# A change to a kernel

A Trainium2 kernel in raw Bass. Each change is traced through the code before it is run; then its result is given, and at the end why.

## The inputs

From the reference program:

~~~python
kernel_name = 'mk_recurrent_d2_jaxref_r8_4ca49e'
~~~

The reference program's inputs, by name, type and shape:

~~~text
L0_attn_x: float32 [2, 1024, 256]
L0_attn_W_Q: float32 [256, 256]
L0_attn_W_K: float32 [128, 256]
L0_attn_W_V: float32 [128, 256]
L0_attn_W_O: float32 [256, 256]
L0_ffn_lut: float32 [16]
L0_ffn_gate_idx: int32 [688, 256]
L0_ffn_up_idx: int32 [688, 256]
L0_ffn_down_idx: int32 [256, 688]
L1_attn_Wx: float32 [256, 256]
L1_attn_Ww: float32 [256, 256]
L1_attn_bw: float32 [256]
L1_attn_Wk: float32 [256, 256]
L1_attn_Wv: float32 [256, 256]
L1_attn_Wr: float32 [256, 256]
L1_attn_Wout: float32 [256, 256]
L1_attn_gamma: float32 [256]
L1_attn_beta: float32 [256]
L1_ffn_gate_w: float32 [8, 256]
L1_ffn_expert_gate: float32 [8, 176, 256]
L1_ffn_expert_up: float32 [8, 176, 256]
L1_ffn_expert_down: float32 [8, 256, 176]
L1_ffn_shared_gate: float32 [352, 256]
L1_ffn_shared_up: float32 [352, 256]
L1_ffn_shared_down: float32 [256, 352]
~~~

## The kernel

This version passes the check below. Parts that the changes do not touch are left out, as marked.

~~~python
from contextlib import ExitStack
import concourse.bass as bass
from concourse import mybir
F32 = mybir.dt.float32
F32R = mybir.dt.float32r
BF16 = mybir.dt.bfloat16
I32 = mybir.dt.int32
U32 = mybir.dt.uint32
ALU = mybir.AluOpType
ACT = mybir.ActivationFunctionType
AX_X = mybir.AxisListType.X
AX_XY = mybir.AxisListType.XY
P = 128
B, S, E = 2, 1024, 256
T = B * S
NT = T // P
KC = E // P
BLK = 512
NB = T // BLK
TPB = BLK // P
HEADS, G, HD = 16, 2, 16
KV = HEADS // G
HALF = HD // 2
NPART = 2
HI, LO = range(NPART)
Q_SLOTS = (HI, HI, LO)
K_SLOTS = (LO, HI, HI)
NROW = len(Q_SLOTS) * HD
NAUG = NROW + NPART
HEAD_ROWS = 64
NQK = 4
VW = 32
INTER = 688
LUT = 16
NI = (INTER + P - 1) // P
FULL = (NI - 1) * P
REST = INTER - FULL
HALF_P = P // 2
GUW = 2 * FULL + HALF_P + REST
# ... lines 40 to 44 left out
NSC = len(SC)
# ... lines 46 to 49 left out
NTL = (2 * T + NE * (P - 1)) // P
# ... lines 51 to 54 left out
def program(nc, a):
    with ExitStack() as ctx:
        m = Mem()
        off = [16512]
        def at(name, shape, dt, offset):
            return nc.alloc_sbuf_tensor_at(name, shape, dt, offset=offset)
        def sem(name):
            return ctx.enter_context(nc.semaphore(name))
        def front_sem(name):
            m.front.append(nc.alloc_semaphore(name))
            return m.front[-1]
        m.front = []
        m.front_sem = front_sem
        m.at, m.sem = at, sem
        m.psum = ctx.enter_context(nc.psum_tensor("psum", [P, 8, BLK], F32))
        m.bank = [m.psum[:, i, :] for i in range(8)]
# ... lines 71 to 77 left out
        m.ident = at("ident", [P, P], F32, b)
        m.rstd0 = at("rstd", [P, NT], F32, b + 512)
        m.mv = at("mv", [P, NT, 2], F32, b + 640)
        b += 1024
# ... lines 82 to 87 stand in the diff
        m.y_rows = nc.dram_tensor("y_rows", (2 * T + NTL * P, E), F32, kind="Internal").ap()
        m.rec_rows = nc.dram_tensor("rec_rows", (B * KV, G * S), F32, kind="Internal").ap()
        qkv_stage(nc, m, a)
        attention_stage(nc, m, a)
# ... lines 92 to 98 left out
def qkv_stage(nc, m, a):
    at, sem, bank = m.at, m.sem, m.bank
    b = m.l0
    m.VS = at("VS", [P, NT, KV, VW], F32, b); b += NT * KV * VW * 4
    m.wo = at("wo_raw", [P, KC, E], F32, b); b += KC * E * 4
    m.p0 = b
    NQ = E + 2 * P + P
    wraw = at("wqkv_raw", [P, KC, NQ], F32, b); b += KC * NQ * 4
    wh = at("wqkv_h", [P, KC, NQ], F32R, b); b += KC * NQ * 4
    wl = at("wqkv_l", [P, KC, NQ], F32R, b); b += KC * NQ * 4
    cos = at("cos", [P, S], F32, b); b += S * 4
    cosk = at("cosk", [P, S], F32, b); b += S * 4
    sin = at("sin", [P, S], F32, b); b += S * 4
# ... lines 112 to 118 stand in the diff
    shift = at("minus_mean_rstd", [P, NT], F32, b); b += NT * 4
    mhalf = at("minus_half", [P, TPB], F32, b); b += 32
    assert b <= nc.sbuf_usable_end, b
    m.qkv_end = b
    local = m.front_sem
    x_in = [local(f"x_in{g}") for g in range(NB)]
    m.wo_in = sem("wo_in")
    w_in, tab_in, id_in = local("w_in"), local("tab_in"), local("id_in")
    w_ready, stats, var_ready, rstd_ready, shift_ready = (
        local(n) for n in ("w_ready", "stats", "var_ready", "rstd_ready", "shift_ready"))
    const_ready, xn_ready, xt_ps, xt_hi, xt_lo = local("const_ready"), local("xn_ready"), local("xt_ps"), local("xt_hi"), local("xt_lo")
# ... lines 130 to 135 stand in the diff
    m.NLUT = KC * GUW + NI * E
    m.NPIECE = 4
    m.PIECE = m.NLUT // m.NPIECE
# ... lines 139 to 147 stand in the diff
        q = n % NQK
        if n >= NQK:
            queue.wait_ge(m.s_ps, (n - NQK + 1) * (S // P) * (G * S // BLK))
        seq = slice(bb * S, (bb + 1) * S)
        for g in heads:
            rows = slice(g * HEAD_ROWS, g * HEAD_ROWS + NROW)
            queue.dma_start(m.KS[q][rows, :].bitcast(F32),
                            m.k_rows[kv * HD:(kv + 1) * HD, :, seq].rearrange("r s t -> (r s) t")).then_inc(m.qk_in[q], 16)
            queue.dma_start(m.QS[q][rows, :].bitcast(F32),
                            m.q_rows[(kv * G + g) * HALF:(kv * G + g + 1) * HALF, :, :, seq]
                            .rearrange("d u s t -> (d u s) t")).then_inc(m.qk_in[q], 16)
    m.load_qk = load_qk
    wh_ready = sem("wh_ready")
    OUTS = m.OUTS = 3 * NPART
    V_BANK = (0, 1, 2, 3)
    TURN_BANK = (0, 2, 2, 0)
    Q_AT = {HI: slice(0, 2), LO: slice(2, 3)}
    K_AT = {LO: slice(0, 1), HI: slice(1, 3)}
    def block_out(sp, tb):
        cols = slice(tb * BLK, (tb + 1) * BLK)
        for i in range(NPART):
            for u in range(3):
                if i == 0:
                    sp.wait_ge(part_hi, 3 * tb + u + 1)
                else:
                    sp.wait_ge(part_lo, 3 * tb + u + 1)
                if u < 2:
                    dst = m.q_rows[:, u, Q_AT[i], cols]
                else:
# ... lines 177 to 188 stand in the diff
        for i in range(TPB):
            nc.scalar.activation(m.VS[:, tb * TPB + i, :, 0:HD],
                                 bank[V_BANK[tb]][:, i * P:(i + 1) * P].rearrange("p (k d) -> p k d", k=KV),
                                 ACT.Copy).then_inc(v_out, 1)
# ... lines 193 to 199 stand in the diff
        if tb == 0:
            dve.wait_ge(tab_in, 64)
        if tb >= 1:
            dve.wait_ge(rot_ready, 3 * tb)
        dve.wait_ge(q_ps, tb + 1)
        nc.vector.tensor_tensor(prod[:, 0, :], bank[4][:], cos[:, pos], ALU.mult).then_inc(prod_q, 1)
        nc.vector.tensor_tensor(prod[:, 1, :], bank[5][:], sin[:, pos], ALU.mult).then_inc(prod_q, 1)
        nc.vector.tensor_tensor(prod[:, 2, :], bank[5][:], cos[:, pos], ALU.mult).then_inc(prod_q, 1)
        nc.vector.tensor_tensor(prod[:, 3, :], bank[4][:], sin[:, pos], ALU.mult).then_inc(prod_q, 1)
        dve.wait_ge(k_ps, tb + 1)
        nc.vector.tensor_tensor(prod[:, 4, :], bank[6][:], cosk[:, pos], ALU.mult).then_inc(prod_k, 1)
        nc.vector.tensor_tensor(prod[:, 5, :], bank[7][:], sink[:, pos], ALU.mult).then_inc(prod_k, 1)
        if tb >= 1:
            dve.wait_ge(part_lo, 3 * tb)
        dve.wait_ge(prod_q, 4 * tb + 4)
# ... lines 215 to 221 stand in the diff
        for g in range(NB):
            sp.dma_start(m.x[:, g * TPB:(g + 1) * TPB, :],
                         a["x"].rearrange("(n p) f -> p n f", p=P)[:, g * TPB:(g + 1) * TPB, :]).then_inc(x_in[g], 16)
        sp.dma_start(cos[:], a["cos"]).then_inc(tab_in, 16)
# ... lines 226 to 229 left out
        for tb in range(S // BLK):
            block_out(sp, tb)
    def project_scalar(act):
# ... lines 233 to 235 left out
        nc.scalar.activation(wh[:], wraw[:], ACT.Copy).then_inc(wh_ready, 1)
        def take_xt(g):
            for kc in range(KC):
                act.wait_ge(xt_ps, g * KC + kc + 1)
                nc.scalar.activation(m.xTh[:, kc, g * BLK:(g + 1) * BLK], bank[TURN_BANK[g] + kc][:],
                                     ACT.Copy).then_inc(xt_hi, 1)
# ... lines 242 to 254 left out
        scale(3)
        take_v(act, 0)
        cut(act, 0)
        take_xt(2)
# ... lines 259 to 264 stand in the diff
        m.load_qk(act, 0, (1,))
# ... lines 266 to 272 stand in the diff
            pool.wait_ge(var_ready, 2 * (g + 1))
            nc.gpsimd.tensor_tensor(m.rstd0[:, g * TPB:(g + 1) * TPB], ve[:, g * TPB:(g + 1) * TPB], mhalf[:],
                                    ALU.pow).then_inc(rstd_ready, 1)
            pool.wait_ge(rstd_ready, g + 1)
# ... lines 277 to 280 left out
        for i in range(NQK - 1):
            nc.gpsimd.memset(m.KS[i][:].bitcast(F32), 1.0).then_inc(ones_ready, 1)
        inverse(0)
        pool.wait_ge(wh_ready, 1)
        nc.gpsimd.tensor_tensor(wl[:], wraw[:], wh[:], ALU.subtract).then_inc(w_ready, 1)
        inverse(1)
# ... lines 287 to 294 stand in the diff
            for i in range(g * TPB, (g + 1) * TPB):
                nc.vector.bn_stats(st[:, i, :], m.x[:, i, :]).then_inc(stats, 1)
            dve.wait_ge(stats, (2 * g + 1) * TPB)
            for i in range(g * TPB, (g + 1) * TPB):
                nc.vector.bn_aggr(m.mv[:, i, :], st[:, i, :]).then_inc(stats, 1)
# ... lines 300 to 302 left out
            nc.vector.tensor_scalar(ve[:, g * TPB:(g + 1) * TPB], m.mv[:, g * TPB:(g + 1) * TPB, 1], EPS, None,
                                    ALU.add).then_inc(var_ready, 1)
        def low(g):
            for kc in range(KC):
                dve.wait_ge(xt_hi, g * KC + kc + 1)
                cols = slice(g * BLK, (g + 1) * BLK)
                nc.vector.tensor_tensor(m.xTl[:, kc, cols], bank[TURN_BANK[g] + kc][:], m.xTh[:, kc, cols],
                                        ALU.subtract).then_inc(xt_lo, 1)
# ... lines 311 to 322 left out
    def project_tensor(pe):
# ... lines 324 to 335 left out
        def project_qk(tb):
            cols = slice(tb * BLK, (tb + 1) * BLK)
# ... lines 338 to 340 left out
            for j in range(4):
                if tb >= 1 and j == 0:
                    pe.wait_ge(prod_q, 4 * tb)
                if tb >= 1 and j == 2:
                    pe.wait_ge(prod_k, 2 * tb)
# ... lines 346 to 378 left out
        mm = nc.tensor.matmul(out, lh, rh, start=False, stop=stop and i == n - 1)
    return mm
def attention_stage(nc, m, a):
    at, sem, bank = m.at, m.sem, m.bank
    NG = B * KV
    NTT = S // P
    NJ = G * S // BLK
    NST = G * S // P
    b = m.p0
    QS, KS, qk_in, load_qk = m.QS, m.KS, m.qk_in, m.load_qk
    wtmp = at("lut_tmp", [P, 2, m.PIECE], F32, b); b += 2 * m.PIECE * 4
    LAG = 2
    NPT = LAG * NJ + 2
    pt = at("probs_t", [P, NPT, BLK], F32, b); b += NPT * BLK * 4
    m.probs_end = b
    b = m.p0 + 34304
# ... lines 395 to 398 left out
    mx = at("row_max", [P, 2, 32], F32, b); b += 2 * 32 * 4
    mT = at("row_max_t", [P, 32], F32, b); b += 32 * 4
    mres = at("max_res", [P, 1, 32], F32, b); b += 32 * 4
    mpt = at("max_parts", [P, NPART, 32], F32R, b); b += NPART * 32 * 4
    den = at("den", [P, NST], F32, b); b += NST * 4
    rden = at("rden", [P, NST], F32, b); b += NST * 4
# ... lines 405 to 418 stand in the diff
    max_ps, max_done, mt_done, mp_done, mp_out, m_in = (
        m.front_sem(n) for n in ("max_ps", "max_done", "mt_done", "mp_done", "mp_out", "m_in"))
    m.s_ps = sem("s_ps")
    s_ps, p_ready, pv_done, o_done = m.s_ps, sem("p_ready"), sem("pv_done"), sem("o_done")
# ... lines 423 to 435 stand in the diff
        return SP[i % 3]
    def leave(sp, n):
        bb, kv = divmod(n, KV)
        sp.wait_ge(o_done, n + 1)
        ct, r = kv // 4, kv % 4 * G * HD
        sp.dma_start(m.den_rows[n].rearrange("(j s) -> j s", j=NJ),
                     osb[HD:P:32, n % 2, :]).then_inc(den_out, 16)
        for j in range(NJ):
            g, half = divmod(j, NJ // G)
            sp.dma_start(m.ctxT[r + g * HD:r + (g + 1) * HD, ct,
                                bb * S + half * BLK:bb * S + (half + 1) * BLK],
                         osb[32 * j:32 * j + HD, n % 2, :]).then_inc(o_out, 16)
# ... lines 448 to 451 left out
    def spread(sp, n):
        bb, kv = divmod(n, KV)
        r = kv % 4 * G * HD
        sp.wait_ge(rden_ready, n + 1)
        if n >= 1:
            sp.wait_ge(rec_in, 16 * G * n)
# ... lines 458 to 461 left out
        for g in range(G):
            sp.dma_start(rec[r + g * HD:r + (g + 1) * HD, (n // 4) % 2, :],
                         m.rec_rows[n, g * S:(g + 1) * S].rearrange("(o s) -> o s", o=1)
                         .broadcast_to([HD, S])).then_inc(rec_in, 16)
    def normalize(pool, c):
        bb, ct = divmod(c, KC)
        pool.wait_ge(o_out, 16 * NJ * 4 * (c + 1))
        pool.wait_ge(rec_in, 16 * G * 4 * (c + 1))
        v = m.ctxT[:, ct, bb * S:(bb + 1) * S]
        nc.gpsimd.tensor_tensor(v, v, rec[:, c % 2, :], ALU.mult).then_inc(norm_done, 1)
    def take_o(act, n):
        act.wait_ge(pv_done, NTT * NJ * (n + 1))
        if n >= 2:
            act.wait_ge(o_out, 16 * NJ * (n - 1))
            act.wait_ge(den_out, 16 * (n - 1))
        nc.scalar.activation(osb[:, n % 2, :], OB[:], ACT.Copy).then_inc(o_done, 1)
# ... lines 478 to 482 left out
    m.leave, m.spread, m.normalize, m.invert, m.NG = leave, spread, normalize, invert, NG
    m.norm_done = norm_done
    m.f_hi, m.f_lo, m.lut_add, m.wsum = f_hi, f_lo, lut_add, wsum
    def place_max(queue, n):
        queue.wait_ge(mp_done, NPART * (n + 1))
        for q in range(4):
            queue.dma_start(m.m_rows[n].rearrange("i (c q s) -> q c i s", q=4, s=32)[q],
                            mpt[32 * q:32 * q + NST, :, :].bitcast(F32)).then_inc(mp_out, 16)
        queue.wait_ge(mp_out, 64 * (n + 1))
        for g in range(G):
            queue.dma_start(QS[n % NQK][g * HEAD_ROWS + NROW:g * HEAD_ROWS + NAUG, :].bitcast(F32),
                            m.m_rows[n, :, g * S:(g + 1) * S]).then_inc(m_in, 16)
    def attend_sync(sp):
        m.project_sync(sp)
# ... lines 497 to 519 stand in the diff
                spread(sp, n - 1)
    def look_add(pool, k):
        c, v = divmod(k, LUT)
        if v == 0:
            return
        slot = c * (LUT - 1) + v - 1
# ... lines 526 to 540 stand in the diff
        pool.wait_ge(mres_done, n + 1)
        if n >= 1:
            pool.wait_ge(mp_out, 64 * n)
        nc.gpsimd.tensor_copy(mpt[:, 0, :], mres[:, 0, :]).then_inc(mp_done, 1)
        pool.wait_ge(mp_done, NPART * n + 1)
        nc.gpsimd.tensor_tensor(mpt[:, 1, :], mres[:, 0, :], mpt[:, 0, :], ALU.subtract).then_inc(mp_done, 1)
    def attend_gpsimd(pool):
        m.project_gpsimd(pool)
        max_parts(pool, 0)
        for n in range(NG):
            for k in range(4 * n, 4 * n + 4 if n < NG - 2 else LUT * NPIECE if n == NG - 2 else 0):
                look_add(pool, k)
                if n + 1 < NG and k == 4 * n + 1:
                    max_parts(pool, n + 1)
            if n % 4 == 1 and n > 4:
                low_part(pool, n // 4 - 1)
                normalize(pool, n // 4 - 1)
# ... lines 558 to 567 stand in the diff
                    act.wait_ge(m.wo_in, 16)
                    nc.scalar.activation(m.woh[:], m.wo[:], ACT.Copy).then_inc(f_hi, 1)
                else:
                    take_high(act, n // 4 - 1)
            for i in range(NTT * NJ):
                k = n * NTT * NJ + i
                if i == LAG * NJ - 1 and n >= 1:
                    take_o(act, n - 1)
                act.wait_ge(s_ps, k + 1)
                if k >= NPT:
                    act.wait_ge(pv_done, k - NPT + 1)
                if n == NG - 1 and i == NTT * NJ // 2:
# ... lines 580 to 585 stand in the diff
        dve.wait_ge(mx_zero, 1)
        def row_max(n, i):
            k = n * NST + i
            dve.wait_ge(max_ps, k + 1)
# ... lines 590 to 597 stand in the diff
                dve.wait_ge(m.part_lo, 3 * NB)
            if n >= 1:
                dve.wait_ge(mres_done, n)
            nc.vector.transpose(mT[:], mx[:, n % 2, :]).then_inc(mt_done, 1)
        def look_up(k):
            c, v = divmod(k, LUT)
# ... lines 604 to 616 stand in the diff
            if i == NST - 1:
                turn_max(0)
        for n in range(NG):
            for i in range(NST):
                k = (n + 1) * NST + AHEAD + i
                if k < NG * NST:
                    row_max(k // NST, k % NST)
                    if k % NST == NST - 1:
                        turn_max(k // NST)
                if i == 12 and n >= 1:
                    invert(dve, n - 1)
                if n < NG - 2 and i % 4 == 0:
                    look_up(4 * n + i // 4)
                elif n == NG - 2 and i % 2 == 1:
# ... lines 631 to 638 stand in the diff
        def rows(g, n):
            return slice(g * HEAD_ROWS, g * HEAD_ROWS + n)
        def maximum(k, h):
            if k >= NG * NST:
                return
# ... lines 644 to 656 stand in the diff
            k = (n * NTT + t) * NJ + i
# ... lines 658 to 666 stand in the diff
                             QS[n % NQK][rows(g, NAUG), half * BLK:(half + 1) * BLK],
                             start=True, stop=True).then_inc(s_ps, 1)
        def weigh(n, t):
            bb, kv = divmod(n, KV)
            for i in range(NJ):
                k = (n * NTT + t) * NJ + i
# ... lines 673 to 676 left out
                nc.tensor.matmul(OB[32 * j:32 * (j + 1), :], m.VS[:, bb * NTT + t, kv, :], pt[:, k % NPT, :],
                                 start=(t == 0), stop=(t == NTT - 1)).then_inc(pv_done, 1)
        fh = m.fh[:, 0:KC * GUW].rearrange("p (c n) -> p c n", c=KC)
        fl = m.fl[:, 0:KC * GUW].rearrange("p (c n) -> p c n", c=KC)
        first = slice(0, BLK)
        def up_two(j):
            c, r = divmod(j, 6)
            w, r = divmod(r, 3)
            if j == 0:
                pe.wait_ge(f_hi, NPIECE)
                pe.wait_ge(f_lo, NPIECE)
                pe.wait_ge(max_done, NG * NST)
            cols = slice(w * FULL + c * P, w * FULL + (c + 1) * P)
            for i in (2 * r, 2 * r + 1):
                kc, term = divmod(i, 3)
                lhs = fl if term == 0 else fh
                rhs = m.xTl if term == 1 else m.xTh
                mm = nc.tensor.matmul(bank[2 * c + w][:], lhs[:, kc, cols], rhs[:, kc, first],
# ... lines 695 to 701 stand in the diff
            for t in range(NTT):
                k = (n + 1) * NST + AHEAD + G * t
                for h in range(2):
# ... lines 705 to 715 left out
                early = n * NTT + t - (NG * NTT - 6 * NEARLY)
                if early >= 0:
                    up_two(early)
        for t in range(NTT - LAG, NTT):
            weigh(NG - 1, t)
    m.attend_sync, m.attend_gpsimd, m.attend_scalar, m.attend_vector, m.attend_tensor = (
        attend_sync, attend_gpsimd, attend_scalar, attend_vector, attend_tensor)
    m.take_o, m.pv_done, m.PV_ALL = take_o, pv_done, NG * NTT * NJ
def ffn_stage(nc, m, a):
    at, sem, bank = m.at, m.sem, m.bank
# ... lines 726 to 756 left out
    m.st = at("bn_st1", [P, 2, TPB, 6], F32, b); b += 2 * TPB * 24
# ... lines 758 to 773 left out
    NQ = NI + 1
    fh = m.fh[:, 0:KC * GUW].rearrange("p (c n) -> p c n", c=KC)
    fl = m.fl[:, 0:KC * GUW].rearrange("p (c n) -> p c n", c=KC)
# ... lines 777 to 781 left out
    def gate_out(act, tb):
        act.wait_ge(down_done, (tb + 1) * NI)
        if tb >= 1:
            act.wait_ge(gs_done, tb)
        nc.scalar.activation(gate[:], m.psum[:, 4:8, 0:E], ACT.Silu).then_inc(gate_done, 1)
    def add_gated(dve, tb):
# ... lines 788 to 791 left out
        slot = (tb * NQ + NI) % 2 * 2
# ... lines 793 to 796 left out
        nc.vector.tensor_tensor(xt, xt, gs[:], ALU.add).then_inc(x_done, 1)
# ... lines 798 to 801 left out
    def ffn_sync(sp):
# ... lines 803 to 805 left out
        sp.wait_ge(m.f_lo, m.NPIECE + 1)
# ... lines 807 to 816 left out
        sp.dma_start(x_rows[:, :, 0:E], zero[:].unsqueeze(1).broadcast_to([P, NTL, E])).then_inc(zero_out, 16)
# ... lines 818 to 832 left out
    def ffn_scalar(act):
        m.attend_scalar(act)
        def cut_ctx(tb):
            act.wait_ge(m.norm_done, KC * (tb * BLK // S + 1))
            cols = slice(tb * BLK, (tb + 1) * BLK)
            nc.scalar.activation(ch[:, :, cols], m.ctxT[:, :, cols], ACT.Copy).then_inc(ctx_hi, 1)
        for tb in range(NB):
            for c, (i0, n) in enumerate(pieces):
# ... lines 841 to 852 left out
                nc.scalar.activation(hh[up, k % 3, :], hf[up, k % 2, :], ACT.Copy).then_inc(hi_done, 1)
                if c == NI - 1:
                    nc.scalar.activation(hh[0:n, k % 3, :], hf[up, k % 2, :], ACT.Copy).then_inc(rest_done, 1)
                if tb == 0 and c >= NI - NB:
                    cut_ctx(c - NI + NB)
                if tb == 1 and c < 4:
                    if c == 0:
                        act.wait_ge(w_in, 16 * 6)
                        act.wait_ge(m.f_lo, m.NPIECE + 1)
                    nc.scalar.activation(wh[:, 1 + c, :, :] if c < 3 else m.woh1[:], raw[:, 2 + c, :, :],
                                         ACT.Copy).then_inc(wh_ready, 1)
            if tb == NB - 1:
                act.wait_ge(wc_ps, 1)
                nc.scalar.activation(wh[:, 0, :, :], wc_banks()[:, :, 0:E], ACT.Copy).then_inc(wh_ready, 1)
# ... lines 867 to 869 left out
    def ffn_vector(dve):
        m.attend_vector(dve)
        def low_ctx(tb):
            cols = slice(tb * BLK, (tb + 1) * BLK)
            dve.wait_ge(ctx_hi, tb + 1)
            nc.vector.tensor_tensor(cl[:, :, cols], m.ctxT[:, :, cols], ch[:, :, cols],
                                    ALU.subtract).then_inc(ctx_lo, 1)
        for tb in range(NB):
            for c, (i0, n) in enumerate(pieces):
# ... lines 879 to 898 left out
                nc.vector.tensor_tensor(low[up, k % 3, :], hf[up, k % 2, :], hh[up, k % 3, :],
                                        ALU.subtract).then_inc(lo_done, 1)
# ... lines 901 to 908 left out
                if (tb, c) in LOW_AT:
                    j = LOW_AT.index((tb, c))
                    dve.wait_ge(wh_ready, j + 1)
                    nc.vector.tensor_tensor(wl[:, 1 + j, :, :] if j < 3 else m.wol1[:], raw[:, 2 + j, :, :],
                                            wh[:, 1 + j, :, :] if j < 3 else m.woh1[:], ALU.subtract).then_inc(wl_ready, 1)
            if tb == NB - 1:
                dve.wait_ge(wh_ready, 5)
                nc.vector.tensor_tensor(wl[:, 0, :, :], wc_banks()[:, :, 0:E], wh[:, 0, :, :],
                                        ALU.subtract).then_inc(wl_ready, 1)
            if tb < NB - 1:
                add_gated(dve, tb)
    def ffn_tensor(pe):
        m.attend_tensor(pe)
        def slot_free(tb, c):
            q = tb * NQ + c - 2
            if q >= 0:
                t0, c0 = divmod(q, NQ)
                if c0 < NI:
                    pe.wait_ge(h_done, t0 * NI + c0 + 1)
# ... lines 928 to 938 left out
        def up(tb, c):
            i0, n = pieces[c]
            cols = slice(tb * BLK, (tb + 1) * BLK)
# ... lines 942 to 953 left out
        def down(tb, c):
# ... lines 955 to 960 left out
            if c == 0 and tb == 0:
                pe.wait_ge(m.f_lo, m.NPIECE + 1)
# ... lines 963 to 980 left out
        for tb in range(NB):
# ... lines 982 to 998 left out
def statistics(nc, dve, m, g, i):
    ts = slice(g * TPB, (g + 1) * TPB)
    src, mv = (m.x[:, ts, :], m.mv1[:, ts, :]) if i == 0 else (m.xa, m.mv2)
# ... lines 1002 to 1006 left out
    for j in range(TPB):
        nc.vector.bn_stats(m.st[:, i, j, :], src[:, j, :]).then_inc(m.stats, 1)
    dve.wait_ge(m.stats, done + TPB)
    for j in range(TPB):
        nc.vector.bn_aggr(mv[:, j, :], m.st[:, i, j, :]).then_inc(m.stats, 1)
    dve.wait_ge(m.stats, done + 2 * TPB)
    nc.vector.tensor_scalar(m.ve[:, i, :], mv[:, :, 1], EPS, None, ALU.add).then_inc(m.var, 1)
# ... lines 1014 to 1017 left out
def norm(nc, dve, m, g, i):
    dve.wait_ge(m.rstd, 2 * g + i + 1)
    for j in range(TPB):
        n = g * TPB + j
        if i == 0:
            nc.vector.tensor_scalar(m.xa[:, j, :], m.x[:, n, :], m.mv1[:, n, 0:1], m.rstd1[:, n:n + 1],
                                    ALU.subtract, ALU.mult).then_inc(m.xa_ready, 1)
# ... lines 1025 to 1030 stand in the diff
NC = S // CH
SMALL = 5
QB = 32
NH = 2
# ... lines 1035 to 1037 left out
def group(t, g):
    bb, ct = divmod(g, KC)
    return t[:, ct, bb * S:(bb + 1) * S]
def time_mix_scales(nc, m):
    at, sem = m.at, m.sem
    Q = [at(f"prod{g}", [P, 2, S], F32, m.p3 + (g + 2) % NCH * NS * CH * 4) for g in range(NCH)]
# ... lines 1044 to 1060 left out
    def show_totals(act, s):
# ... lines 1062 to 1067 left out
        else:
            nc.scalar.activation(m.bank[5 if s == 8 else 7][:, 0:NCH * S // s], TOT[s][:].rearrange("p g n -> p (g n)"),
                                 ACT.Copy).then_inc(m.tot_ps, 1)
# ... lines 1071 to 1130 left out
def time_mix_in_stage(nc, m, a):
    at, sem, bank = m.at, m.sem, m.bank
# ... lines 1133 to 1157 left out
    before = at("before", [P, P + NE], F32, b); b += (P + NE) * 4
# ... lines 1159 to 1213 left out
    def first_rows(act, n):
# ... lines 1215 to 1218 left out
        nc.scalar.activation(row_at(n)[:, E:], ex[:, n, :], ACT.Copy).then_inc(early_ready, 1)
    def routed_rows(dve, n):
# ... lines 1221 to 1226 left out
        nc.vector.tensor_scalar(row_at(n)[:, 0:E], m.x[:, n, :], m.mv1[:, n, 0:1], m.rstd1[:, n:n + 1],
                                ALU.subtract, ALU.mult).then_inc(m.xr_ready, 1)
# ... lines 1229 to 1244 left out
    ITEMS = [("w", 0), ("k", 0), ("r", 0), ("w", 1), ("k", 1), ("r", 1), ("v", 0), ("v", 1)]
    NIT = len(ITEMS)
# ... lines 1247 to 1255 left out
    def take(eng, k, tb):
        kind, i = ITEMS[k % NIT]
        cols = slice(tb * BLK, (tb + 1) * BLK)
# ... lines 1259 to 1262 left out
        elif kind == "r":
            nc.scalar.activation(m.R[:, i, cols], rbank(k), ACT.Sigmoid).then_inc(act_out, 1)
        elif kind == "k":
            nc.vector.tensor_copy(m.K[:, i, cols], rbank(k)).then_inc(dve_out, 1)
# ... lines 1267 to 1269 left out
    with nc.Block() as block:
# ... lines 1271 to 1299 left out
        def _(act):
            m.ffn_scalar(act)
            def out_b(g):
# ... lines 1303 to 1309 left out
                nc.scalar.activation(yh[:, :, g * BLK:(g + 1) * BLK], yf[:, g % 2, :, :], ACT.Copy).then_inc(yh_ready, 1)
            def out_a(g):
                for kc in range(KC):
# ... lines 1313 to 1315 left out
                    nc.scalar.activation(xt[:, kc, :], bank[kc], ACT.Copy).then_inc(xt_ready, 1)
# ... lines 1317 to 1346 left out
        def _(dve):
            m.ffn_vector(dve)
            def once_normed(g):
                if g >= 1:
                    dve.wait_ge(ta_ps, g * KC)
                for j in range(TPB):
                    n = g * TPB + j
                    nc.vector.tensor_scalar(xa[:, j, :], m.x[:, n, :], m.mv1[:, n, 0:1], m.rstd1[:, n:n + 1],
                                            ALU.subtract, ALU.mult).then_inc(xa_ready, 1)
            def low(g):
                dve.wait_ge(yh_ready, g + 1)
                cols = slice(g * BLK, (g + 1) * BLK)
                nc.vector.tensor_tensor(yl[:, :, cols], yf[:, g % 2, :, :], yh[:, :, cols],
                                        ALU.subtract).then_inc(yl_ready, 1)
# ... lines 1361 to 1504 left out
        def _(pe):
# ... lines 1506 to 1554 left out
            def project(g, first, end):
                cols = slice(g * BLK, (g + 1) * BLK)
# ... lines 1557 to 1601 left out
def time_mix_stage(nc, m, a):
    at, sem, bank = m.at, m.sem, m.bank
# ... lines 1604 to 1631 left out
    def once_normed(dve, g):
        for j in range(TPB):
            n = g * TPB + j
            nc.vector.tensor_scalar(m.xa1[:, j, :], m.x[:, n, :], m.mv1[:, n, 0:1], m.rstd1[:, n:n + 1],
                                    ALU.subtract, ALU.mult).then_inc(m.e_xa, 1)
# ... lines 1637 to 1680 left out
    def take_y(act, g):
        act.wait_ge(ty_ps, g + 1)
        bb, ct = divmod(g, KC)
        nc.scalar.activation(yh[:, ct, bb * S:(bb + 1) * S], m.psum[:, 2 * (g % 2):2 * (g % 2) + 2, :]
                             .rearrange("p b c -> p (b c)"), ACT.Copy).then_inc(tyh_done, 1)
    def mix_scalar(act):
        def keep_result(i):
            act.wait_ge(so_ps, i + 1)
            nc.scalar.activation(m.s[:, 2 * i:2 * i + 2, :], bank[4 + i].rearrange("p (n e) -> p n e", n=2),
                                 ACT.Copy).then_inc(so_done_act, 1)
        def high_w(i):
            e = ORDER[i]
            nc.scalar.activation(m.wh[:, expert(e)], m.raw[:, expert(e)], ACT.Copy).then_inc(m.w_hi, 1)
        def take_k(g):
# ... lines 1695 to 1697 left out
            nc.scalar.activation(kT[g % 2][:], m.psum[:, 4:6, :].rearrange("p b (n c) -> p (b n) c", c=P),
                                 ACT.Copy).then_inc(kt_done, 1)
# ... lines 1700 to 1704 left out
        for g in range(NCH):
            act.wait_ge(r_done, NCH + g + 1)
            for h in range(NH):
                rows = slice(h * LD, (h + 1) * LD)
                nc.scalar.activation(R2[g][rows, h, :], group(m.R, g)[rows, :], ACT.Copy).then_inc(r2_in, 1)
        m.show_totals(act, 4)
        m.show_totals(act, 8)
        for g in range(NCH):
            act.wait_ge(lev_ps, 2 * ((g + 2) % NCH + 1))
            nc.scalar.activation(A[g][:].rearrange("p n t -> p (n t)"), m.ident1[:, 0:1].broadcast_to([P, NS * CH]),
                                 ACT.Copy, scale=0.0).then_inc(a_zero, 1)
        m.show_totals(act, 16)
        for g in range(NCH):
            act.wait_ge(r_done, SMALL * NCH + g + 1)
            for h in range(NH):
                rows = slice(h * LD, (h + 1) * LD)
                nc.scalar.activation(group(m.R, g)[rows, :], R2[g][rows, h, :], ACT.Copy).then_inc(r_back, 1)
        for g in range(NCH):
            act.wait_ge(a_zero, g + 1)
            act.wait_ge(lev_take, SMALL * NCH + g + 1)
            for q in range(4):
                r = slice(QB * q, QB * (q + 1))
                nc.scalar.activation(A[g][r, :, r], AD[g][r, :, :], ACT.Copy).then_inc(ad_put, 1)
            if g == 2:
                take_k(0)
        for g in range(NCH):
            if g >= 1:
                take_k(g)
            if g == 1:
# ... lines 1734 to 1736 left out
                nc.scalar.activation(m.wh[:, SHARED], m.raw[:, SHARED], ACT.Copy).then_inc(m.e_wh, 1)
# ... lines 1738 to 1766 left out
    def first_high(act):
        act.wait_ge(ty_ps, NCH)
        for kc in range(KC):
            act.wait_ge(m.e_t_ps, kc + 1)
            nc.scalar.activation(m.x0h[:, kc, :], bank[kc], ACT.Copy).then_inc(m.e_xh, 1)
    def first_low(dve):
        for kc in range(KC):
            dve.wait_ge(m.e_xh, kc + 1)
            nc.vector.tensor_tensor(m.x0l[:, kc, :], bank[kc], m.x0h[:, kc, :], ALU.subtract).then_inc(m.e_xl, 1)
    def low_w(dve, i):
        e = ORDER[i]
        dve.wait_ge(m.w_hi, i + 1)
        nc.vector.tensor_tensor(m.wl[:, expert(e)], m.raw[:, expert(e)], m.wh[:, expert(e)],
                                ALU.subtract).then_inc(m.w_lo, 1)
    m.low_w = low_w
    def low_y(dve, g):
        dve.wait_ge(tyh_done, g + 1)
        dve.wait_ge(kt_ps, NCH)
        bb, ct = divmod(g, KC)
# ... lines 1786 to 1870 left out
    def mix_tensor(pe):
# ... lines 1872 to 1918 left out
        def update(g):
            bb, ct = divmod(g, KC)
# ... lines 1921 to 1930 left out
        def output(g):
            bb, ct = divmod(g, KC)
# ... lines 1933 to 2002 left out
def experts_stage(nc, m, a):
    at, sem, bank = m.at, m.sem, m.bank
# ... lines 2005 to 2048 left out
    NQ = NSC + 1
    SH = NE * EW
    def slot(q):
# ... lines 2052 to 2066 left out
    with nc.Block() as block:
        @block.sync
        def _(sp):
# ... lines 2070 to 2081 left out
            for tb in range(NB):
                for c in range(2):
                    rows = slice(c * T + tb * BLK, c * T + (tb + 1) * BLK)
# ... lines 2085 to 2415 left out
def kernel(**inputs):
# ... lines 2417 to 2420 left out
    def rows(*arrays):
        return np.concatenate(arrays, 0)
# ... lines 2423 to 2443 left out
    down_idx, gate_idx, up_idx = i["L0_ffn_down_idx"].T, i["L0_ffn_gate_idx"], i["L0_ffn_up_idx"]
# ... lines 2445 to 2460 left out
    before = np.concatenate([(tile[:, None] < tile[None, :]) & (expert[:, None] == expert[None, :]),
                             expert[:, None] == np.arange(NE)[None, :]], 1).astype(np.float32)
    marks = np.zeros((P, NT, 4), np.float32)
    marks[:, :, 0] = np.arange(NT)[None, :] * P + p[:, None]
    slot = (np.arange(NTL)[None, :] * P + p[:, None]).astype(np.float32)
    unused = np.zeros((P, NTL, 4), np.float32)
    unused[:, :, 0], unused[:, :, 3] = T + slot, -1.0
    arrays = dict(
# ... lines 2469 to 2472 left out
        gu_idx=rows(gate_idx[:FULL], up_idx[:FULL], gate_idx[FULL:], no_entry(gate_idx, HALF_P - REST), up_idx[FULL:]).T,
        down_idx=rows(down_idx[:FULL], rest, rest),
# ... lines 2475 to 2489 left out
~~~

## The check

Each version is built for the chip and then run in the instruction-level simulator with its race detector on. The run must end, and the outputs must be finite and agree with the reference within bounds. A version can fail by a data race, a semaphore race, a deadlock, NaN or inf, wrong values, a read of memory that it has not written, or a refusal by the build. The simulator fills memory that was never written with NaN and refuses most reads of bytes that still belong to an earlier tile.

## Change 1, to the kernel above

~~~diff
--- before.py
+++ after.py
@@ -82,6 +82,7 @@
         m.l0 = b
         m.q_rows = nc.dram_tensor("q_rows", (HEADS * HALF, 2, len(Q_SLOTS), T), F32, kind="Internal").ap()
         m.k_rows = nc.dram_tensor("k_rows", (KV * HD, len(K_SLOTS), T), F32, kind="Internal").ap()
+        m.kd_rows = nc.dram_tensor("kd_rows", (KV * HD, len(K_SLOTS), B * BLK), F32, kind="Internal").ap()
         m.m_rows = nc.dram_tensor("m_rows", (B * KV, NPART, G * S), F32, kind="Internal").ap()
         m.den_rows = nc.dram_tensor("den_rows", (B * KV, G * S), F32, kind="Internal").ap()
         m.x_rows = nc.dram_tensor("x_rows", (NTL * P, XW), F32, kind="Internal").ap()
@@ -112,7 +113,8 @@
     sink = at("sink", [P, S], F32, b); b += S * 4
     xn = at("xn", [P, 2, TPB, E], F32, b); b += 2 * TPB * E * 4
     prod = at("rope_prod", [P, 6, BLK], F32, b); b += 6 * BLK * 4
-    rot = at("rotated", [P, 3, BLK], F32, b); b += 3 * BLK * 4
+    m.rot_at = b
+    rot = at("rotated", [P, 2, BLK], F32, b); b += 3 * BLK * 4
     st = at("bn_st", [P, NT, 6], F32, b); b += NT * 6 * 4
     ve = at("var_eps", [P, NT], F32, b); b += NT * 4
     nmean = at("minus_mean", [P, NT], F32, b); b += NT * 4
@@ -130,6 +132,8 @@
     q_ps, k_ps, v_ps, v_out = local("q_ps"), local("k_ps"), local("v_ps"), local("v_out")
     prod_q, prod_k, rot_ready, part_hi, part_lo = (
         local(n) for n in ("prod_q", "prod_k", "rot_ready", "part_hi", "part_lo"))
+    kd_ready, kd_hi, kd_lo = local("kd_ready"), local("kd_hi"), local("kd_lo")
+    m.kd_out = kd_out = local("kd_out")
     ones_ready = m.ones_ready = sem("ones_ready")
     part_out = m.part_out = [sem("part_out0"), sem("part_out1")]
     m.qk_in = [sem(f"qk_in{i}") for i in range(NQK)]
@@ -139,9 +143,14 @@
     m.qk_at = nc.sbuf_usable_end // 32 * 32 - 2 * NQK * S * 4
     m.QS = [at(f"QS{i}", [P, S], F32R, m.qk_at + i * S * 4) for i in range(NQK)]
     m.KS = [at(f"KS{i}", [P, S], F32R, m.qk_at + (NQK + i) * S * 4) for i in range(NQK)]
-    part_at = m.qk_at - 2 * 3 * NPART * BLK * 4
+    part_at = m.part_at = m.qk_at - 2 * 3 * NPART * BLK * 4
     assert b <= part_at, b
     part = at("part", [P, 2, 3, NPART, BLK], F32R, part_at)
+    krot = [at("k_rotated0", [P, BLK], F32, m.rot_at + 2 * BLK * 4), at("k_rotated1", [P, BLK], F32, m.p0)]
+    kd = at("k_diff", [P, BLK], F32, m.p0 + BLK * 4)
+    kdl = at("k_diff_l", [P, BLK], F32R, m.p0 + BLK * 4)
+    kdh = at("k_diff_h", [P, BLK], F32R, m.qkv_end)
+    assert 2 * BLK * 4 <= KC * NQ * 4
     LOADS = m.LOADS = 2 * G
     def load_qk(queue, n, heads=range(G)):
         bb, kv = divmod(n, KV)
@@ -177,12 +186,34 @@
                     dst = m.k_rows[:, K_AT[i], cols]
                 src = part[:, tb % 2, u, i, :].bitcast(F32).unsqueeze(1).broadcast_to([P, dst.shape[1], BLK])
                 sp.dma_start(dst, src).then_inc(part_out[tb % 2], 16)
+    def rotated(tb, u):
+        return rot[:, u, :] if u < 2 else krot[tb % 2][:]
+    def difference(pool, bb):
+        pool.wait_ge(rot_ready, 6 * bb + 6)
+        if bb >= 1:
+            pool.wait_ge(kd_out, 32 * bb)
+        nc.gpsimd.tensor_tensor(kd[:], krot[0][:], krot[1][:], ALU.subtract).then_inc(kd_ready, 1)
+    def difference_high(act, bb):
+        act.wait_ge(kd_ready, bb + 1)
+        if bb >= 1:
+            act.wait_ge(kd_out, 32 * bb)
+        nc.scalar.activation(kdh[:], kd[:], ACT.Copy).then_inc(kd_hi, 1)
+    def difference_low(pool, bb):
+        pool.wait_ge(kd_hi, bb + 1)
+        nc.gpsimd.tensor_tensor(kdl[:], kd[:], kdh[:], ALU.subtract).then_inc(kd_lo, 1)
+    def difference_out(sp, bb):
+        sp.wait_ge(kd_hi, bb + 1)
+        sp.wait_ge(kd_lo, bb + 1)
+        for i, src in ((HI, kdh), (LO, kdl)):
+            dst = m.kd_rows[:, K_AT[i], bb * BLK:(bb + 1) * BLK]
+            sp.dma_start(dst, src[:].bitcast(F32).unsqueeze(1).broadcast_to([P, dst.shape[1], BLK])).then_inc(kd_out, 16)
+    m.difference_out, m.difference_high = difference_out, difference_high
     def cut(act, tb):
         for u in range(3):
             act.wait_ge(rot_ready, 3 * tb + u + 1)
             if tb >= 2:
                 act.wait_ge(part_out[tb % 2], 16 * OUTS * (tb // 2))
-            nc.scalar.activation(part[:, tb % 2, u, 0, :], rot[:, u, :], ACT.Copy).then_inc(part_hi, 1)
+            nc.scalar.activation(part[:, tb % 2, u, 0, :], rotated(tb, u), ACT.Copy).then_inc(part_hi, 1)
     def take_v(act, tb):
         act.wait_ge(v_ps, tb + 1)
         act.wait_ge(const_ready, 2)
@@ -193,7 +224,7 @@
     def low_parts(pool, tb):
         for u in range(3):
             pool.wait_ge(part_hi, 3 * tb + u + 1)
-            nc.gpsimd.tensor_tensor(part[:, tb % 2, u, 1, :], rot[:, u, :], part[:, tb % 2, u, 0, :],
+            nc.gpsimd.tensor_tensor(part[:, tb % 2, u, 1, :], rotated(tb, u), part[:, tb % 2, u, 0, :],
                                     ALU.subtract).then_inc(part_lo, 1)
     def rope(dve, tb):
         pos = slice((tb % (S // BLK)) * BLK, (tb % (S // BLK) + 1) * BLK)
@@ -215,7 +246,9 @@
         nc.vector.tensor_tensor(rot[:, 0, :], prod[:, 0, :], prod[:, 1, :], ALU.subtract).then_inc(rot_ready, 1)
         nc.vector.tensor_tensor(rot[:, 1, :], prod[:, 2, :], prod[:, 3, :], ALU.add).then_inc(rot_ready, 1)
         dve.wait_ge(prod_k, 2 * tb + 2)
-        nc.vector.tensor_tensor(rot[:, 2, :], prod[:, 4, :], prod[:, 5, :], ALU.add).then_inc(rot_ready, 1)
+        if tb >= NB // 2:
+            dve.wait_ge(kd_ready, 1)
+        nc.vector.tensor_tensor(krot[tb % 2][:], prod[:, 4, :], prod[:, 5, :], ALU.add).then_inc(rot_ready, 1)
     m.block_out, m.part_lo = block_out, part_lo
     m.v_out, m.prod_q, m.prod_k = v_out, prod_q, prod_k
     def project_sync(sp):
@@ -259,6 +292,7 @@
         take_v(act, 1)
         cut(act, 1)
         take_xt(3)
+        difference_high(act, 0)
         for i in range(2):
             act.wait_ge(part_out[i], 16 * OUTS)
         act.wait_ge(ones_ready, NQK)
@@ -266,7 +300,7 @@
         cut(act, 2)
         take_v(act, 2)
         take_v(act, 3)
-        cut(act, 3)
+    m.cut = cut
     def project_gpsimd(pool):
         def inverse(g):
             pool.wait_ge(const_ready, 1)
@@ -287,8 +321,11 @@
         inverse(2)
         inverse(3)
         nc.gpsimd.memset(m.KS[NQK - 1][:].bitcast(F32), 1.0).then_inc(ones_ready, 1)
-        for tb in range(NB):
-            low_parts(pool, tb)
+        for bb in range(B):
+            for tb in (2 * bb, 2 * bb + 1):
+                low_parts(pool, tb)
+            difference(pool, bb)
+            difference_low(pool, bb)
     def project_vector(dve):
         def statistics(g):
             dve.wait_ge(x_in[g], 16)
@@ -405,14 +442,21 @@
     m.p1 = b = max(b, m.qkv_end)
     NLUT, NPIECE, PIECE = m.NLUT, m.NPIECE, m.PIECE
     idx = at("lut_idx", [P, NLUT], I32, b)
+    down_at = b + KC * GUW * 4
+    m.fh = at("ffn_h", [P, NLUT], F32R, b); b += NLUT * 4
+    wsum_at = b
+    wsum = at("lut_sum", [P, NLUT], F32, b)
     m.fl = at("ffn_l", [P, NLUT], F32R, b); b += NLUT * 4
-    m.fh = at("ffn_h", [P, NLUT], F32R, b); b += NLUT * 4
     m.woh = at("wo_h", [P, KC, E], F32R, b); b += KC * E * 4
     m.wol = at("wo_l", [P, KC, E], F32R, b); b += KC * E * 4
     m.w1 = b
-    wsum = at("lut_sum", [P, 2, PIECE], F32, b); b += 2 * PIECE * 4
+    KD = [at(f"KD{i}", [P, BLK], F32R, o) for i, o in enumerate((down_at, down_at + BLK * 4, m.probs_end, b))]
+    b += BLK * 4
     lut = at("lut", [P, LUT], F32, b); b += LUT * 4
     assert b <= m.qk_at, b
+    relus = [at(f"relu{i}", [P, BLK], F32, o) for i, o in enumerate(
+        (m.probs_end + BLK * 4, down_at + 2 * BLK * 4, wsum_at, wsum_at + BLK * 4))]
+    assert m.probs_end + 2 * BLK * 4 <= m.p0 + 34304 and wsum_at + 2 * BLK * 4 <= m.part_at
     lut_in, idx_in, lut_prod, lut_add, f_hi, f_lo = (
         sem(n) for n in ("lut_in", "idx_in", "lut_prod", "lut_add", "f_hi", "f_lo"))
     mx_zero = sem("mx_zero")
@@ -423,13 +467,34 @@
     o_out, den_out, den_in, rden_ready, rden_out, rec_in, norm_done = (
         sem(n) for n in ("o_out", "den_out", "den_in", "rden_ready", "rden_out", "rec_in", "norm_done"))
     mres_done = sem("mres_done")
+    relu_done = m.front_sem("relu_done")
+    kd_in = [m.front_sem(f"kd_in{i}") for i in range(4)]
     gu_ps = m.gu_ps = sem("gu_ps")
     NEARLY = 2
     m.NEARLY = NEARLY
     AHEAD = 10
     def paired(n, t):
         return (2, 3, 0, 1) if (n + 1) * NST + AHEAD + G * t < NG * NST else (2, 0, 3, 1)
-    MX = [bank[0:2], bank[2:4]]
+    FIRST = NST + AHEAD
+    def pair(k):
+        return 2 * (k % 4) if k < FIRST else 2 * (k % 2)
+    def by_relu(k):
+        return k < FIRST or k % 4 == 3
+    def relu_number(k):
+        return k if k < FIRST else FIRST + (k - FIRST) // 4
+    def diff_tile(n):
+        return n if n < 2 else 2 + n % 2
+    def load_diff(sp, n):
+        bb, kv = divmod(n, KV)
+        q = diff_tile(n)
+        if n == 2:
+            sp.wait_ge(m.prod_k, 2 * NB)
+        if n >= 4:
+            sp.wait_ge(max_done, (n - 1) * NST)
+        for g in range(G) if n < 2 else (1,):
+            sp.dma_start(KD[q][g * HEAD_ROWS:g * HEAD_ROWS + NROW, :].bitcast(F32),
+                         m.kd_rows[kv * HD:(kv + 1) * HD, :, bb * BLK:(bb + 1) * BLK].rearrange("r s t -> (r s) t")
+                         ).then_inc(kd_in[q], 16)
     SP = bank[4:7]
     OB = bank[7]
     def ring(i):
@@ -497,23 +562,37 @@
         for i in range(2):
             sp.wait_ge(m.part_out[i], 16 * m.OUTS)
         sp.wait_ge(m.ones_ready, NQK)
+        m.difference_out(sp, 0)
         load_qk(sp, 0, (0,))
-        for n in range(1, NQK):
+        load_qk(sp, 1)
+        sp.wait_ge(m.kd_out, 32)
+        for n in range(2):
+            load_diff(sp, n)
+        for n in range(2, NQK):
             load_qk(sp, n)
-        for tb in range(NB // 2, NB):
-            m.block_out(sp, tb)
+        sp.dma_start(idx[:, 0:KC * GUW].rearrange("p (c n) -> p c n", c=KC),
+                     a["gu_idx"].rearrange("(c p) n -> p c n", p=P)).then_inc(idx_in, 16)
+        m.block_out(sp, NB // 2)
+        load_diff(sp, 2)
+        place_max(sp, 0)
+        m.block_out(sp, NB // 2 + 1)
+        m.difference_out(sp, 1)
         for i in range(2):
             sp.wait_ge(m.part_out[i], 16 * m.OUTS * NB // 2)
+        sp.wait_ge(m.kd_out, 64)
         sp.dma_start(lut[:], a["lut"].rearrange("(o s) -> o s", o=1).broadcast_to([P, LUT])).then_inc(lut_in, 16)
-        sp.dma_start(idx[:, 0:KC * GUW].rearrange("p (c n) -> p c n", c=KC),
-                     a["gu_idx"].rearrange("(c p) n -> p c n", p=P)).then_inc(idx_in, 16)
-        sp.dma_start(idx[:, KC * GUW:].rearrange("p (c n) -> p c n", c=NI),
-                     a["down_idx"].rearrange("(c p) n -> p c n", p=P)).then_inc(idx_in, 16)
+        load_diff(sp, 3)
         for n in range(NG):
             if n >= 1:
                 if n + NQK - 1 < NG:
                     load_qk(sp, n + NQK - 1)
                 leave(sp, n - 1)
+            if n == 1:
+                sp.wait_ge(max_done, 2 * NST)
+                sp.dma_start(idx[:, KC * GUW:].rearrange("p (c n) -> p c n", c=NI),
+                             a["down_idx"].rearrange("(c p) n -> p c n", p=P)).then_inc(idx_in, 16)
+            if 2 <= n < NG - 2:
+                load_diff(sp, n + 2)
             if n + 1 < NG:
                 place_max(sp, n + 1)
             if n >= 1:
@@ -526,15 +605,15 @@
         pool.wait_ge(lut_prod, k + 1)
         if slot >= 1:
             pool.wait_ge(lut_add, slot)
-        nc.gpsimd.tensor_tensor(wsum[:, c % 2, :], wsum[:, c % 2, :], wtmp[:, slot % 2, :],
-                                ALU.add).then_inc(lut_add, 1)
+        w = wsum[:, c * PIECE:(c + 1) * PIECE]
+        nc.gpsimd.tensor_tensor(w, w, wtmp[:, slot % 2, :], ALU.add).then_inc(lut_add, 1)
     def low_part(pool, c):
         cols = slice(c * PIECE, (c + 1) * PIECE)
         if c == 0:
             pool.wait_ge(f_hi, 1)
             nc.gpsimd.tensor_tensor(m.wol[:], m.wo[:], m.woh[:], ALU.subtract).then_inc(f_lo, 1)
         pool.wait_ge(f_hi, c + 2)
-        nc.gpsimd.tensor_tensor(m.fl[:, cols], wsum[:, c % 2, :], m.fh[:, cols], ALU.subtract).then_inc(f_lo, 1)
+        nc.gpsimd.tensor_tensor(m.fl[:, cols], wsum[:, cols], m.fh[:, cols], ALU.subtract).then_inc(f_lo, 1)
     def max_parts(pool, n):
         pool.wait_ge(mt_done, n + 1)
         nc.gpsimd.tensor_scalar(mres[:, 0, :], mT[:], -1.0, None, ALU.mult).then_inc(mres_done, 1)
@@ -558,10 +637,19 @@
     def take_high(act, c):
         cols = slice(c * PIECE, (c + 1) * PIECE)
         act.wait_ge(lut_add, (c + 1) * (LUT - 1))
-        nc.scalar.activation(m.fh[:, cols], wsum[:, c % 2, :], ACT.Copy).then_inc(f_hi, 1)
+        nc.scalar.activation(m.fh[:, cols], wsum[:, cols], ACT.Copy).then_inc(f_hi, 1)
+    def part_above(act, k):
+        act.wait_ge(max_ps, k + 1)
+        nc.scalar.activation(relus[k % 4 if k < FIRST else 0][:], bank[pair(k)], ACT.Relu).then_inc(relu_done, 1)
     def attend_scalar(act):
         m.project_scalar(act)
-        place_max(act, 0)
+        part_above(act, 0)
+        part_above(act, 1)
+        m.cut(act, NB - 1)
+        for k in range(2, FIRST):
+            part_above(act, k)
+            if k == 12:
+                m.difference_high(act, 1)
         for n in range(NG):
             if n == 2 or n >= 5 and n % 4 == 1:
                 if n == 2:
@@ -580,6 +668,9 @@
                     take_high(act, NPIECE - 1)
                 nc.scalar.activation(pt[:, k % NPT, :], ring(k)[:], ACT.Exp,
                                      scale=float(E) ** -0.5).then_inc(p_ready, 1)
+                unit = (n + 1) * NST + AHEAD + G * (i // NJ) + 1
+                if i % NJ == NJ - 1 and unit < NG * NST and by_relu(unit):
+                    part_above(act, unit)
     def attend_vector(dve):
         m.project_vector(dve)
         nc.vector.memset(mx[:], 0.0).then_inc(mx_zero, 1)
@@ -590,8 +681,14 @@
             if i == 0 and n >= 2:
                 dve.wait_ge(mt_done, n - 1)
             col = i % G * NTT + i // G
-            nc.vector.tensor_reduce(mx[:, n % 2, col:col + 1], m.psum[:, 2 * (k % 2):2 * (k % 2) + 2, :],
-                                    AX_XY, ALU.max).then_inc(max_done, 1)
+            out, j = mx[:, n % 2, col:col + 1], pair(k)
+            if by_relu(k):
+                dve.wait_ge(relu_done, relu_number(k) + 1)
+                above = relus[k % 4 if k < FIRST else 0]
+                nc.vector.tensor_tensor_reduce(above[:], bank[j + 1], above[:], 1.0, LOWEST, ALU.add, ALU.max,
+                                               out).then_inc(max_done, 1)
+            else:
+                nc.vector.tensor_reduce(out, m.psum[:, j:j + 2, :], AX_XY, ALU.max).then_inc(max_done, 1)
         def turn_max(n):
             dve.wait_ge(max_done, NST * (n + 1))
             if n == 0:
@@ -604,13 +701,14 @@
             cols = slice(c * PIECE, (c + 1) * PIECE)
             if k == 0:
                 dve.wait_ge(lut_in, 16)
+                dve.wait_ge(idx_in, 16)
+                dve.wait_ge(max_done, FIRST)
+            if (c + 1) * PIECE > KC * GUW and v == 0:
                 dve.wait_ge(idx_in, 32)
             slot = c * (LUT - 1) + v - 1
             if v >= 1 and slot >= 2:
                 dve.wait_ge(lut_add, slot - 1)
-            if v == 0 and c >= 2:
-                dve.wait_ge(f_lo, c)
-            nc.vector.tensor_scalar(wsum[:, c % 2, :] if v == 0 else wtmp[:, slot % 2, :], idx[:, cols], float(v),
+            nc.vector.tensor_scalar(wsum[:, cols] if v == 0 else wtmp[:, slot % 2, :], idx[:, cols], float(v),
                                     lut[:, v:v + 1], ALU.is_equal, ALU.mult).then_inc(lut_prod, 1)
         for i in range(NST + AHEAD):
             row_max(i // NST, i % NST)
@@ -631,8 +729,7 @@
                     look_up(4 * n + i // 2)
         last = slice((NPIECE - 1) * PIECE, NLUT)
         dve.wait_ge(f_hi, NPIECE + 1)
-        nc.vector.tensor_tensor(m.fl[:, last], wsum[:, (NPIECE - 1) % 2, :], m.fh[:, last],
-                                ALU.subtract).then_inc(f_lo, 1)
+        nc.vector.tensor_tensor(m.fl[:, last], wsum[:, last], m.fh[:, last], ALU.subtract).then_inc(f_lo, 1)
     def attend_tensor(pe):
         m.project_tensor(pe)
         pe.wait_ge(m.ones_ready, NQK)
@@ -644,13 +741,22 @@
             n, i = divmod(k, NST)
             if i == 0 and h == 0:
                 pe.wait_ge(qk_in[n % NQK], 16 * m.LOADS * (n // NQK + 1))
-            if k >= 2 and h == 0:
-                pe.wait_ge(max_done, k - 1)
+            back = 4 if k < FIRST else 2
+            if k >= back and h == 0:
+                pe.wait_ge(max_done, k - back + 1)
             if k == 1 and h == 0:
                 pe.wait_ge(m.v_out, NT)
+            if k == 2 and h == 0:
+                pe.wait_ge(m.prod_q, 4 * NB)
+                pe.wait_ge(m.prod_k, 2 * NB)
             st, g = divmod(i, G)
-            mm = nc.tensor.matmul(MX[k % 2][h][:], QS[n % NQK][rows(g, NROW), st * P:(st + 1) * P],
-                                  KS[n % NQK][rows(g, NROW), h * BLK:(h + 1) * BLK], start=True, stop=True)
+            keys = KS[n % NQK][rows(g, NROW), h * BLK:(h + 1) * BLK]
+            if by_relu(k) and h == 0:
+                q = diff_tile(n)
+                pe.wait_ge(kd_in[q], 32 if n < 2 else 16 * (n // 2))
+                keys = KD[q][rows(g, NROW), :]
+            mm = nc.tensor.matmul(bank[pair(k) + h], QS[n % NQK][rows(g, NROW), st * P:(st + 1) * P], keys,
+                                  start=True, stop=True)
             if h == 1:
                 mm.then_inc(max_ps, 1)
         def scores(n, t, i):
@@ -658,9 +764,6 @@
             g, half = divmod(paired(n, t)[i], NJ // G)
             if t == 0 and i == 0:
                 pe.wait_ge(m_in, 16 * G * (n + 1))
-            if n == 0 and t == 0 and i == 0:
-                pe.wait_ge(m.prod_q, 4 * NB)
-                pe.wait_ge(m.prod_k, 2 * NB)
             if k >= 3:
                 pe.wait_ge(p_ready, k - 2)
             nc.tensor.matmul(ring(k)[:], KS[n % NQK][rows(g, NAUG), t * P:(t + 1) * P],
@@ -695,7 +798,7 @@
                                       start=(i == 0), stop=(i == 5))
             if j % 6 == 5:
                 mm.then_inc(gu_ps, 1)
-        for k in range(NST + AHEAD):
+        for k in range(FIRST):
             maximum(k, 0)
             maximum(k, 1)
         for n in range(NG):
@@ -1025,6 +1128,7 @@
         else:
             nc.vector.tensor_scalar(m.xb[:, n, :], m.xa[:, j, :], m.mv2[:, j, 0:1], m.rstd2[:, j:j + 1],
                                     ALU.subtract, ALU.mult).then_inc(m.xb_ready, 1)
+LOWEST = -3.4028234663852886e38
 LH, LD = 4, 64
 NCH = 2 * B
 CH = 128
~~~

### Trace

1. Diff in order.
 - `kd_rows` in DRAM, [128, 3, 1024].
 - `rot` shrinks to two rows. `krot[0]` takes the old third row, `krot[1]` sits at `p0`, `kd`/`kdl` at `p0+2048`, `kdh` at `qkv_end`. Semaphores `kd_ready`, `kd_hi`, `kd_lo`, `kd_out` are new.
 - Pool, ACT and SP get the `difference*` helpers. `cut` and `low_parts` read `rotated`. `rope` writes `krot[tb % 2]`.
 - `cut(act, 3)` moves into `attend_scalar`, after `part_above` 0 and 1.
 - `fh` now lies over `idx`, and `fl` over a full-width `wsum`. `KD[0..3]` and `relus[0..3]` are overlays.
 - Units below `FIRST` = 16+10 = 26 use all eight PSUM banks, later ones banks 0-3. `relu_done` and `kd_in` are new.
 - SP's order changes: `idx` is loaded in two parts, and `place_max` 0 moves from ACT to SP.
 - DVE uses `tensor_tensor_reduce` on relu units. The `f_lo` wait in `look_up` goes.
 - PE: `prod_q`/`prod_k` waits move from the first scores to unit 2.

2. Arithmetic. `kd` = even block minus odd block, and `keys = KD[q]` feeds h=0 while h=1 keeps block 1. relu(q·(k0-k1)) + q·k1 = max(q·k0, q·k1), which is what the row maximum needs. ACT reads bank j, DVE reads bank j+1 and an SBUF tile, so there is one PSUM input per instruction. Closed.

3. PSUM recycling. Unit 4 waits `max_done` ≥ 1 and reuses unit 0's banks 0,1. Unit 25 waits 22 (unit 21). Unit 26 goes to banks 0,1, last used by unit 24, and waits 25. Unit 27 goes to banks 2,3 (unit 25) and waits 26. Units 2 and 3 enter banks 4-7 behind `prod_q` 16 and `prod_k` 8. The first scores enter bank 4, used by unit 22. Whether unit 26's wait precedes them lies in lines left out (705-715).

4. Relu counts. ACT issues units 0..25, then at `i % NJ == 3` looks at 27, 29, 31, … and takes those with k%4==3. `relu_number(27)` = 26, `relu_number(31)` = 27, `relu_number(255)` = 83, all consecutive. Reuse of `relus[k % 4]`: unit 4's `max_ps` implies unit 0's `max_done`. Later, relu 31 follows matmul 31, which waited 30, past unit 27. Closed.

5. Cycle among ACT, DVE, PE? Of the `KD` tiles, `part_above` 0 and 1 need only `KD[0]`, loaded after batch 0's difference. `cut(act, 3)` then waits for rope 3, which waits `kd_ready` ≥ 1, already reachable. `difference_low(1)` on Pool waits `kd_hi` 2, given after relu 12, and units 0..12 need nothing further from Pool. `place_max(sp, 0)` needs `turn_max(0)` after unit 15. No cycle.

6. `idx_in` waits 16 and then 32. The second load waits `max_done` 32. DVE's 32nd increment is unit 31, issued after `look_up(0)`'s wait of 16, so the early wait cannot be met by the later DMA. That load covers `KD[0]`, `KD[1]` and `relus[1]` (3 × 2048 = 6144 = 1536 × 4 bytes), all dead after unit 31. Closed.

7. `wsum`, `fl`, `fh`. `take_high(c)` waits `(c+1)*15` adds, so every read of `idx` piece c is past. `fl` is written elementwise over `wsum` after `f_hi`. `look_up(0)` waits `max_done` ≥ 26 before overwriting `relus[2]` and `relus[3]`. Closed.

8. Overlays at the front of `p0`. `krot[1]` and `kd` replace `wraw`, read by ACT for `wh` and by Pool for `wl`. K projections use the split weights and so follow. `kdh` at `qkv_end` could meet `idx` only if `p1` is within 2048 bytes of `qkv_end`; lines 395-398, left out, decide it.

9. Overlays at `probs_end`. NLUT = 2×1392 + 6×256 = 4320, PIECE = 1080. `wtmp` takes 8640 bytes and `pt` 10×2048 = 20480, so `probs_end` = `p0`+29120. On the projection side: three weight tiles of 5120 give 15360; `cos`, `cosk`, `sin` of 4096 each give 27648; `sink` is 27648..31744; `xn` is 31744..39936.
 - `KD[2]` is 29120..31168, inside `sink`. `load_diff` has `if n == 2: sp.wait_ge(m.prod_k, 2 * NB)`, so its overwrite waits for rope 3's reads. Closed.
 - `relus[0]` is `m.probs_end + BLK * 4` = 31168..33216. It covers the last 576 bytes of `sink`, columns 880..1023, and the start of `xn`.

10. Who still reads those `sink` columns? `rope(dve, 3)` has `pos` = 512..1024 and issues `tensor_tensor(prod[:, 5, :], bank[7][:], sink[:, pos], ALU.mult)`, incrementing `prod_k` to 8. Does the first write of `relus[0]`, `part_above(act, 0)`, wait for that?
 - It waits `max_ps` ≥ 1, unit 0 on PE. Unit 0 waits `qk_in[0]`, `kd_in[0]` ≥ 32 and `ones_ready`. `prod_k` is waited only at `k == 2 and h == 0`.
 - `kd_in[0]` follows `kd_out` 32, from `difference(0)` behind `rot_ready` 6: ropes 0 and 1.
 - ACT itself has passed `cut(act, 2)`, which waits `rot_ready` 9: rope 2. `take_v(3)` waits `v_ps`, from PE. `cut(act, 3)`, which waits for rope 3, now comes after `part_above` 0 and 1.
 - PE's `project_qk(3)` waits `prod_q` 12 and `prod_k` 6, rope 2 again. The remaining projection lines are left out, but the explicit `prod_k` wait placed on unit 2 would be redundant if projection already waited for 8.

11. So no printed chain leads from rope 3's read of `sink` columns 880..1023 on DVE to ACT's relu 0 write of the same bytes. The architecture page of the Trainium skill says engines run in parallel and are ordered only by semaphores. The overlap with `xn` is harmless if its readers are PE's earlier transposes. The removed order (no ACT write at `probs_end` before the scores) used to hide this region.

12. Weighing. The counts, banks and cycles close. The fault met first is the write-after-read on the `sink` tail: `relus[0]` at unit 0 against rope 3, unordered on the printed lines whatever the timing. Two hidden spots remain (bank 4 at the first scores, `kdh` against `idx`); both would also be races. The race detector is expected to report a data race in SBUF.

Verdict before the run: it fails with a data race (chance of passing: 17 in 100).

### Result

The version failed with a data race.

~~~text
RaceCondition: Single-core race (core 0)
WRITE(relu0_108) without proper synchronization with prior op READ(sink_63) which is DVE instruction #81, but this WRITE is only synchronized with DVE instructions through #75.
Prior Instruction I-3459 : DVE TensorTensor out=[dt.float32@rope_prod_65_set+2560:[[3072, 128], [1, 512]]] in=[dt.float32@psum_set+3584:[[4096, 128], [1, 512]], dt.float32@sink_63_set+512:[[1024, 128], [1, 512]]] op=AluOpType.mult  update:S[prod_k]++1
[cut]
~~~

## Trying a fix

Steps 9 to 11 found this fault: the write is `relu0` by `part_above(act, 0)`, the prior read DVE #81 on `sink`, known only through #75. The message is cut. ACT needs `prod_k` at 8 first; waiting there leaves units 0 and 1 free on PE.

~~~diff
--- before.py
+++ after.py
@@ -644,4 +644,5 @@
     def attend_scalar(act):
         m.project_scalar(act)
+        act.wait_ge(m.prod_k, 2 * NB)
         part_above(act, 0)
         part_above(act, 1)
~~~

`prod_k` reaches 8 only when the last product with `sink` is complete, so relu 0 follows every read of the tail. No cycle shows: rope 3's products need rope 2 and `project_qk(3)`, neither of which needs relu 0. The total is exact, so no later increment can meet the wait. Left-out lines still hide bank 4 at the first scores and `kdh` against its neighbours, either of which may race next. Chance of passing: 66 in 100.

The patched version passed the check.

The pass confirms the cure in the simulator: relu 0 now follows all of rope 3's products; the patched version was not run on a chip. It gives up the overlap of relus 0 and 1 with those products. The forecast's claim that `project_qk(3)` does not need relu 0 rests partly on left-out lines; the run ended, so no cycle arose. PE's own `prod_k` wait at unit 2 stays.

## Why change 1 failed

The rule that decides the case comes from the architecture page of the Trainium skill: engines run in parallel and are ordered only by semaphores. Before the change, the `pt` tiles also overlaid `sink`, but ACT wrote them only after the first scores, in front of which PE waited `m.prod_k, 2 * NB`. ACT had by then also passed `cut(act, 3)`, which waits for rope 3; the change moved it behind relus 0 and 1. A chip may be harmed too, since relu data could reach rope 3 as sines; not run.

The trace in hindsight. The forecast before the run was right, and by the real cause. Steps 9 and 10 decided it, and they hold on a recount: 29120, 31168, 576 bytes and the missing `prod_k` wait. Steps 3 and 8 rested on left-out lines (bank 4 at the first scores, `kdh` against `idx`), and step 11 left the `xn` overlap conditional on its readers. The patched version leaves the code of the first two unchanged, so its clean run settles them for the simulator's check, not for a chip; the `xn` overlap is clean there too, but with the added wait also in front of the relu 0 write. The last sentence of step 11 is inexact: the printed old layout had no attention tile in the bytes of `relus[0]`, and PE's `prod_k` wait moved earlier, from the first scores to unit 2. The order that the change took away is that of `cut(act, 3)`, which used to end `project_scalar`.

To carry over. When a change places a new tile over a region of an earlier stage, compute its byte range and find, for every old tile beneath it, what orders its last read and write before the first new write. When a wait moves behind other work, as that of `cut(act, 3)` moved behind relus 0 and 1, check that this work does not need it.
